# A change to a kernel

A Trainium2 kernel in Tile for eight cores. Each change is traced through the code before it is run; then its result is given, and at the end why.

## The kernel

This version passes the check below.

~~~python
from concourse import mybir
import concourse.bass as bass
from concourse.masks import make_identity
AF = mybir.ActivationFunctionType
OP = mybir.AluOpType
ET = mybir.EngineType
BF = mybir.dt.bfloat16
F32 = mybir.dt.float32
I16 = mybir.dt.int16
GROUPS = [list(range(8))]
CODE_LO = 14209
STEPS = [1024 >> k for k in range(11)]
BIG = 30000.0
W = 64
PIECES = [(0, 512), (512, 1024), (1024, 1536), (1536, 2048)]
def input_shard_spec():
    return {"x": (("core_a", "core_b", "hbm"), None)}
def kernel(tc, ins, outs):
    nc = tc.nc
    pid = nc.partition_id()
    with tc.sbuf_pool(name="sb", bufs=1) as sb, tc.psum_pool(name="ps", bufs=1) as ps:
        with tc.manual_schedule(engines={ET.PE, ET.DVE, ET.Activation, ET.Pool, ET.SP}):
            body(tc, nc, ins, outs[0], pid, sb, ps)
def body(tc, nc, ins, out, pid, sb, ps):
    V, A, P, T = nc.vector, nc.scalar, nc.gpsimd, nc.tensor
    cnt = [0]
    def st(shape, dt, name, tag=None):
        cnt[0] += 1
        nm = "%s_%d" % (name, cnt[0])
        return sb.tile(shape, dt, name=nm, tag=tag or nm)
    def pt(shape, dt, name, bank):
        cnt[0] += 1
        return ps.tile(shape, dt, name="%s_%d" % (name, cnt[0]), offset=2048 * bank)
    def gather(pairs, patterns):
        ctx = tc.collective(replica_groups=GROUPS, shared_outs=[o[:] for o, _ in pairs], sems=len(pairs))
        cc = ctx.__enter__()
        left = [len(pairs)]
        sends = []
        def mk(k):
            def f():
                o, s = pairs[k]
                inc = cc.remote_dma_broadcast_einops(o[:], s, remote_sem=cc.sems[k], repeat=patterns[k])
                cc.wait_inc(cc.sems[k], inc, acquire=[o[:]])
                left[0] -= 1
                if left[0] == 0:
                    ctx.__exit__(None, None, None)
            return f
        return [mk(k) for k in range(len(pairs))]
    xo = st([128, 2, 256], BF, "xo")
    nc.sync.dma_start(out=xo[:], in_=ins["x"].rearrange("(t p) d -> p t d", p=128))
    def loadw(key, k, n, eng, idx=None, dst=None):
        t = dst if dst is not None else st([128, k // 128, n], BF, key)[:]
        s = ins[key] if idx is None else ins[key][idx]
        eng.dma_start(out=t, in_=s.rearrange("(c p) n -> p c n", p=128))
        return t
    w1 = loadw("L0_gnn_W1", 256, 64, A)
    w2 = st([64, 64], BF, "w2")
    A.dma_start(out=w2[:], in_=ins["L0_gnn_W2"][:, :])
    w3 = loadw("L0_gnn_W3", 256, 64, A)
    adjT = st([128, 16, 256], BF, "adjT")
    adjr = [st([128, 2048], BF, "adjr", tag="ta%d" % i) for i in range(2)]
    for i in range(2):
        nc.sync.dma_start(out=adjr[i][:], in_=ins["adj"][bass.ds(pid * 256 + i * 128, 128), :])
    ident = st([128, 128], BF, "ident")
    make_identity(nc, ident[:])
    mhalf = st([128, 2], F32, "mhalf")
    P.memset(mhalf[:], -0.5)
    hall = st([128, 8, 2, 258], BF, "hall")
    kall1 = st([64, 8, 256], BF, "kall1")
    hx = st([128, 2, 258], BF, "hx")
    km1 = st([64, 256], BF, "km1")
    send_k1, send_h = gather([(kall1, km1[:]), (hall, hx[:])], ["R p f -> S p R f", "R p t f -> S p R t f"])
    V.memset(hx[:, :, 256:257], 1.0)
    V.memset(hx[:, :, 257:258], 0.0)
    ones = st([128, 128], BF, "ones")
    V.memset(ones[:], 1.0)
    eshift = st([128, 2, 256], BF, "eshift")
    V.memset(eshift[:], 0.0)
    def warm(n, bank):
        pp = pt([128, 512], F32, "warm", bank)
        for _ in range(n):
            T.matmul(pp[:], ident[:], eshift[:].rearrange("p a b -> p (a b)"), start=True, stop=True)
    warm(4, 5)
    w1T = st([64, 256], BF, "w1T")
    pp = pt([64, 256], BF, "w1Tp", 6)
    for c in range(2):
        T.transpose(pp[:, c * 128:(c + 1) * 128], w1[:, c, :], ident[:])
    A.copy(w1T[:], pp[:])
    w12 = st([128, 2, 64], BF, "w12")
    pp = pt([128, 2, 64], F32, "w12p", 7)
    for c in range(2):
        T.matmul(pp[:, c, :], w1T[:, c * 128:(c + 1) * 128], w2[:], start=True, stop=True)
    A.copy(w12[:], pp[:])
    def rstd(mv, sl, name, n, eps=1e-5):
        rs = st([128, n], F32, name + "rs")
        ve = st([128, n], F32, name + "ve")
        V.tensor_scalar(out=ve[:], in0=mv[:, sl, 1], scalar1=eps, scalar2=None, op0=OP.add)
        P.tensor_tensor(out=rs[:], in0=ve[:], in1=mhalf[:, 0:n], op=OP.pow)
        return rs
    mv0 = st([128, 2, 2], F32, "mv0")
    bs0 = [st([128, 6], F32, "ln0bs") for _ in range(2)]
    rs = [None, None]
    for i in range(2):
        V.bn_stats(out=bs0[i][:], in_=xo[:, i, :])
    for i in range(2):
        V.bn_aggr(out=mv0[:, i, :], in_=bs0[i][:])
    for i in range(2):
        rs[i] = rstd(mv0, slice(i, i + 1), "ln0", 1)
    nident = st([128, 128], BF, "nident")
    V.tensor_scalar(out=nident[:], in0=ident[:], scalar1=-1.0, scalar2=None, op0=OP.mult)
    for i in range(2):
        V.tensor_copy(eshift[:, i, i * 128:(i + 1) * 128], ident[:])
    xm = st([128, 2, 256], F32, "xm")
    for i in range(2):
        V.tensor_scalar(out=xm[:, i, :], in0=xo[:, i, :], scalar1=mv0[:, i, 0:1], scalar2=mv0[:, i, 0:1], op0=OP.max, op1=OP.subtract)
    for i in range(2):
        V.tensor_scalar(out=hx[:, i, 0:256], in0=xm[:, i, :], scalar1=rs[i][:], scalar2=None, op0=OP.mult)
    adp = {}
    def adj_tr(i, hf, c0, c1):
        if c0 == 0:
            adp[i, hf] = pt([128, 8, 128], BF, "adp", 4 + 2 * i + hf)
        pp = adp[i, hf]
        for c in range(c0, c1):
            T.transpose(pp[:, c, :], adjr[i][:, (hf * 8 + c) * 128:(hf * 8 + c + 1) * 128], ident[:])
    def adj_ev(i, hf):
        dst = adjT[:, hf * 8:(hf + 1) * 8, i * 128:(i + 1) * 128]
        if hf == 0:
            A.copy(dst, adp[i, hf][:])
        else:
            V.tensor_copy(dst, adp[i, hf][:])
    warm(2, 5)
    adj_tr(0, 0, 0, 2)
    hT = st([128, 2, 256], BF, "hT")
    for i in range(2):
        isl = slice(i * 128, (i + 1) * 128)
        pp = pt([128, 2, 128], BF, "hTp", 2 + i)
        for c in range(2):
            T.transpose(pp[:, c, :], hx[:, i, c * 128:(c + 1) * 128], ident[:])
        if i == 0:
            A.copy(hT[:, :, isl], pp[:])
        else:
            V.tensor_copy(hT[:, :, isl], pp[:])
    adj_tr(0, 0, 2, 6)
    def qk(srcT, km, name, bk, bq):
        kp = pt([64, 256], F32, name + "kp", bk)
        for c in range(2):
            T.matmul(kp[:], w3[:, c, :], srcT[:, c, :], start=(c == 0), stop=(c == 1))
        qp = pt([64, 256], F32, name + "qp", bq)
        for c in range(2):
            T.matmul(qp[:], w12[:, c, :], srcT[:, c, :], start=(c == 0), stop=(c == 1))
        A.copy(km[:], kp[:])
        qT = st([64, 256], BF, name + "qT")
        V.tensor_copy(qT[:], qp[:])
        return qT
    qT = qk(hT, km1, "s1", 0, 1)
    send_k1()
    send_h()
    adj_tr(0, 0, 6, 8)
    adj_ev(0, 0)
    for i, hf in [(0, 1), (1, 0), (1, 1)]:
        adj_tr(i, hf, 0, 8)
        adj_ev(i, hf)
    maskb = st([128, 16, 256], BF, "maskb")
    def hc(c, lo=0, hi=257):
        return hall[:, c // 2, c % 2, lo:hi]
    adjc = st([128, 16, 256], BF, "adjc")
    V.memset(adjc[:, 0, 0:1], 0.0)
    S = nc.sync
    S.dma_start(out=adjc[:], in_=ins["adj"][:, bass.ds(pid * 256, 256)].rearrange("(c p) d -> p c d", p=128))
    wsa = loadw("L1_gnn_W_sa", 256, 256, S)
    acol = st([128, 2, 2], BF, "acol")
    for n in range(2):
        S.dma_start(out=acol[:, :, n:n + 1], in_=ins["L1_gnn_a_sa"][:, n * 256:(n + 1) * 256].rearrange("a (c p) -> p c a", p=128))
    u3 = st([128, 2, 512], BF, "u3")
    for s in range(2):
        loadw("L0_gnn_U3", 256, 256, S, s, u3[:, :, s * 256:(s + 1) * 256])
    u1 = [loadw("L0_gnn_U1", 256, 256, S, s) for s in range(2)]
    u2 = [loadw("L0_gnn_U2", 256, 256, S, s) for s in range(2)]
    bet = st([128, 256], BF, "bet")
    S.dma_start(out=bet[:], in_=ins["L0_gnn_beta"][:].partition_broadcast(128))
    gam = st([128, 256], BF, "gam")
    S.dma_start(out=gam[:], in_=ins["L0_gnn_gamma"][:].partition_broadcast(128))
    wgb = st([128, 2, 258], BF, "wgb")
    S.dma_start(out=wgb[:, :, 0:256], in_=ins["L1_gnn_W_gcnb"].rearrange("(c p) n -> p c n", p=128))
    wright = st([128, 2, 2], BF, "wright")
    for n, key in enumerate(["L1_gnn_Wa", "L1_gnn_Wb"]):
        S.dma_start(out=wgb[:, :, 256 + n:257 + n], in_=ins[key][:, 0:256].rearrange("a (c p) -> p c a", p=128))
        S.dma_start(out=wright[:, :, n:n + 1], in_=ins[key][:, 256:512].rearrange("a (c p) -> p c a", p=128))
    brow = st([1, 258], BF, "brow")
    S.dma_start(out=brow[:, 0:256], in_=ins["L1_gnn_b_gcnb"][None, :])
    S.dma_start(out=brow[:, 256:257], in_=ins["L1_gnn_ba"][None, :])
    S.dma_start(out=brow[:, 257:258], in_=ins["L1_gnn_bb"][None, :])
    tail_b = [st([128, 2048], BF, "tb") for _ in range(2)]
    tail_a = [st([128, 704], BF, "tA") for i in range(2)]
    jrk = [st([128, 1536], BF, "jr") for _ in range(2)]
    class Search:
        def __init__(s, qT, kall, name, side, before, mid):
            s.name, s.side, s.later = name, side, None
            s.es, s.C9, s.t, s.cd, s.R, s.S, s.acc = ([None] * 2 for _ in range(7))
            nm, big, parts = [None] * 2, [None] * 2, ([(0, 512), (512, 2048)], [(0, 2048)])
            for i in range(2):
                big[i] = [pt([128, hi - lo], F32, name + "big", 4 * i + lo // 512) for lo, hi in parts[i]]
                for k, (lo, hi) in enumerate(parts[i]):
                    for q in range(lo // 512, hi // 512):
                        T.matmul(big[i][k][:, q * 512 - lo:q * 512 - lo + 512], qT[:, i * 128:(i + 1) * 128], kall[:, 2 * q:2 * q + 2, :], start=True, stop=True)
                mx = [st([128, 1], F32, name + "mx") for _ in parts[i]]
                for k in range(len(parts[i])):
                    V.reduce_max(out=mx[k][:], in_=big[i][k][:], axis=mybir.AxisListType.X)
                nm[i] = st([128, 1], F32, name + "nm")
                V.tensor_scalar(out=nm[i][:], in0=mx[0][:], scalar1=mx[-1][:], scalar2=-1.0, op0=OP.max, op1=OP.mult)
                if i == 0:
                    before()
                s.t[i] = st([128, 2], I16, name + "t")
                P.memset(s.t[i][:, 0:1], CODE_LO + STEPS[0])
                P.memset(s.t[i][:, 1:2], CODE_LO + STEPS[0] - 32768)
            for i in range(2):
                s.es[i] = st([128, 2048], BF, name + "e", tag="e%d" % i)
                z = [st([128, 1], F32, name + "z") for _ in parts[i]]
                for k, (lo, hi) in enumerate(parts[i]):
                    A.activation(s.es[i][:, lo:hi], big[i][k][:], AF.Exp, bias=nm[i][:], accum_out=z[k][:])
                s.C9[i] = st([128, 1], F32, name + "C")
                if len(z) == 1:
                    P.tensor_scalar(out=s.C9[i][:], in0=z[0][:], scalar1=0.9, scalar2=None, op0=OP.mult)
                else:
                    P.tensor_scalar(out=s.C9[i][:], in0=z[0][:], scalar1=z[1][:], scalar2=0.9, op0=OP.add, op1=OP.mult)
            mid()
            s.half(0, 0)
        def half(s, n, i, other=None):
            t, e = s.t[i], s.es[i]
            NA = 0 if (n, i) == (0, 0) else {None: 1408, "A": 1344, "V": 1472}[s.later and s.later[1]]
            tp, tn = t[:, 0:1].bitcast(BF), t[:, 1:2].bitcast(BF)
            w = STEPS[n]
            s.R[i] = None
            if NA:
                s.R[i] = st([128, 1], F32, s.name + "R")
                A.activation(jrk[i][:, 0:NA], e[:, 0:NA], AF.Relu, bias=tn, accum_out=s.R[i][:])
                V.tensor_scalar(out=tail_b[i][:, 0:NA], in0=e[:, 0:NA], scalar1=tp, scalar2=tp, op0=OP.is_ge, op1=OP.mult)
            s.cd[i] = st([128, 2], I16, s.name + "cd")
            P.tensor_scalar(out=s.cd[i][:], in0=t[:], scalar1=(-1.0 if w == 1 else -w / 2.0), scalar2=None, op0=OP.add)
            if other is not None:
                s.fin(other, 1 - i)
            s.S[i] = st([128, 1], F32, s.name + "S")
            junk = tail_a[i][:, 0:2048 - NA] if NA else tail_b[i][:]
            V.scalar_tensor_tensor(out=junk, in0=e[:, NA:], scalar=tp, in1=e[:, NA:], op0=OP.is_ge, op1=OP.mult, accum_out=s.S[i][:])
            if NA:
                s.acc[i] = acc = pt([128, W], F32, s.name + "acc", 4 * i)
                na = NA // W
                for c in range(na):
                    T.matmul(acc[:], ident[:], tail_b[i][:, c * W:(c + 1) * W], start=(c == 0), stop=(c == na - 1))
            s.side_step()
        def side_step(s):
            if s.later is not None:
                s.later[0]()
            f = s.side.pop(0) if s.side else None
            s.later = f() if f else None
        def fin(s, n, i):
            w = STEPS[n]
            if s.R[i] is None:
                F, thr = s.S[i], s.C9[i]
            else:
                F = st([128, 1], F32, s.name + "F")
                V.reduce_sum(out=F[:], in_=s.acc[i][:], axis=mybir.AxisListType.X)
                ths = st([128, 1], F32, s.name + "ths")
                P.tensor_tensor(out=ths[:], in0=s.C9[i][:], in1=s.S[i][:], op=OP.subtract)
                thr = st([128, 1], F32, s.name + "thr")
                P.tensor_tensor(out=thr[:], in0=ths[:], in1=s.R[i][:], op=OP.subtract)
            u = st([128, 1], F32, s.name + "u")
            P.tensor_scalar(out=u[:], in0=F[:], scalar1=thr[:], scalar2=float(w), op0=OP.is_ge, op1=OP.mult)
            tn = st([128, 2], I16, s.name + "t")
            P.tensor_tensor(out=tn[:], in0=s.cd[i][:], in1=u[:].to_broadcast([128, 2]), op=OP.add)
            s.t[i] = tn
        def run(s):
            N = len(STEPS)
            s.half(0, 1, 0)
            for n in range(1, N):
                s.half(n, 0, n - 1)
                s.half(n, 1, n)
            s.mask(0, N - 1)
            s.mask(1)
            while s.later is not None or s.side:
                s.side_step()
        def mask(s, i, other=None):
            am = s.am[i] = st([128, 2048], BF, s.name + "am", tag="ta%d" % i)
            def ge(lo, hi):
                V.tensor_scalar(out=tail_b[i][:, lo:hi], in0=s.es[i][:, lo:hi], scalar1=s.t[i][:, 0:1].bitcast(BF), scalar2=None, op0=OP.is_ge)
            ge(0, 512)
            for k, (lo, hi) in enumerate(PIECES):
                if k == 1:
                    ge(512, 2048)
                V.tensor_tensor(out=am[:, lo:hi], in0=tail_b[i][:, lo:hi], in1=s.es[i][:, lo:hi], op=OP.mult)
                if k == 1 and other is not None:
                    s.fin(other, 1 - i)
        am = [None, None]
        def apply(s, rhs, dve_j, post):
            amT = st([128, 16, 256], BF, s.name + "amT", tag="amT")
            accs = [pt([128, 257], F32, s.name + "xap", 4 * i + 3) for i in range(2)]
            def tr(j):
                i, k = divmod(j, 4)
                lo, hi = PIECES[k]
                pp = pt([128, 4, 128], BF, s.name + "tp", (1, 2, 5, 6)[j % 4])
                for c in range(4):
                    T.transpose(pp[:, c, :], s.am[i][:, lo + c * 128:lo + (c + 1) * 128], ident[:])
                dst = amT[:, lo // 128:hi // 128, i * 128:(i + 1) * 128]
                if j == dve_j:
                    V.tensor_copy(dst, pp[:])
                else:
                    A.copy(dst, pp[:])
            def mm(j):
                i, k = divmod(j, 4)
                for c in range(4 * k, 4 * k + 4):
                    T.matmul(accs[i][:], amT[:, c, i * 128:(i + 1) * 128], rhs(c), start=(c == 0), stop=(c == 15))
            warm(2, 0)
            for j in range(3):
                tr(j)
            for j in range(8):
                mm(j)
                if j + 3 < 8:
                    tr(j + 3)
            post(accs)
    y1 = st([128, 2, 256], BF, "y1")
    rc = st([128, 2, 2], F32, "rc")
    wm = st([128, 2, 512], BF, "wm")
    wall = st([128, 8, 2, 512], BF, "wall", tag="wall")
    y1T = st([128, 2, 256], BF, "y1T")
    D = {}
    def y_mm(i, c0, c1):
        def f():
            if c0 == 0:
                D[i] = pt([128, 258], F32, "yp", 2 + 4 * i)
                T.matmul(D[i][:, 0:257], ident[:], hx[:, i, 0:257], start=True, stop=False)
            for c in range(c0, c1):
                T.matmul(D[i][:, 0:257], adjT[:, c, i * 128:(i + 1) * 128], hc(c), start=False, stop=(c == 15))
        return f
    def cs_mm(i):
        def f():
            d = D[i][:, 257:258]
            T.matmul(d, ident[:], ones[:, 0:1], start=True, stop=False)
            for c in range(16):
                T.matmul(d, adjc[:, c, i * 128:(i + 1) * 128], ones[:, 0:1], start=False, stop=(c == 15))
            def ev():
                s = st([128, 2], F32, "rcs")
                V.tensor_scalar(out=s[:], in0=D[i][:, 256:258], scalar1=1e-12, scalar2=None, op0=OP.max)
                V.reciprocal(rc[:, i, :], s[:])
                A.copy(y1[:, i, :], D[i][:, 0:256])
            return ev, "A"
        return f
    def w_scale(i):
        def ev():
            for k in range(2):
                V.tensor_scalar(out=wm[:, i, k * 256:(k + 1) * 256], in0=y1[:, i, :], scalar1=rc[:, i, k:k + 1], scalar2=None, op0=OP.mult)
            if i == 1:
                gather([(wall, wm[:])], ["R p t f -> S p R t f"])[0]()
        return lambda: (ev, "V")
    def warmer(n, bank):
        return lambda: warm(n, bank)
    def y1t():
        pp = pt([128, 2, 256], BF, "y1tp", 7)
        for c in range(2):
            for i in range(2):
                T.transpose(pp[:, c, i * 128:(i + 1) * 128], y1[:, i, c * 128:(c + 1) * 128], ident[:])
        A.copy(y1T[:], pp[:])
    vcol = st([128, 2, 1], BF, "vcol")
    vrep = st([128, 2, 128], BF, "vrep")
    wsaT = st([128, 2, 256], BF, "wsaT")
    arep = st([128, 2, 128], BF, "arep")
    vrb = st([128, 256], BF, "vrb")
    xb = st([128, 2, 256], F32, "xb")
    def before2():
        pp = pt([128, 2, 256], BF, "wsatp", 4)
        for c in range(2):
            for i in range(2):
                T.transpose(pp[:, c, i * 128:(i + 1) * 128], wsa[:, i, c * 128:(c + 1) * 128], ident[:])
        A.copy(wsaT[:], pp[:])
        pp = pt([128, 2], F32, "vp", 5)
        for m in range(2):
            for c in range(2):
                T.matmul(pp[:, m:m + 1], wsaT[:, c, m * 128:(m + 1) * 128], acol[:, c, 0:1], start=(c == 0), stop=(c == 1))
        pr = pt([128, 256], F32, "vrp", 6)
        for c in range(2):
            T.matmul(pr[:], arep[:, c, :], wsaT[:, c, :], start=(c == 0), stop=(c == 1))
        A.copy(vcol[:, :, 0], pp[:])
        A.copy(vrb[:], pr[:])
        for m in range(2):
            P.tensor_copy(vrep[:, m, :], vcol[:, m, :].to_broadcast([128, 128]))
    def misc():
        for c in range(2):
            P.tensor_copy(arep[:, c, :], acol[:, c, 1:2].to_broadcast([128, 128]))
        for i in range(2):
            P.tensor_tensor(out=xb[:, i, :], in0=xo[:, i, :], in1=bet[:], op=OP.add)
    side1 = [None, cs_mm(0), w_scale(0)]
    side1 += [y_mm(1, c, c + 4) for c in (0, 4, 8, 12)] + [cs_mm(1), w_scale(1)] + [None] * 8 + [warmer(2, 2)] * 4
    s1 = Search(qT, kall1, "s1", side1, lambda: warm(4, 7), y_mm(0, 0, 16))
    s1.run()
    vT = st([128, 4, 256], BF, "vT")
    def v_mm(k, c0, c1, bank):
        def f():
            if c0 == 0:
                D["v", k] = pt([128, 256], F32, "vp", bank)
            pp = D["v", k]
            for c in range(c0, c1):
                T.matmul(pp[:], wall[:, c // 2, c % 2, k * 128:(k + 1) * 128], adjT[:, c, :], start=(c == 0), stop=False)
            if c1 == 16:
                for i in range(2):
                    T.matmul(pp[:], wm[:, i, k * 128:(k + 1) * 128], eshift[:, i, :], start=False, stop=(i == 1))
        return f
    def v_ev(k):
        A.copy(vT[:, k, :], D["v", k][:])
    xa1 = st([128, 2, 256], BF, "xa1")
    xaT = st([128, 2, 256], BF, "xaT")
    km2 = st([64, 256], BF, "km2")
    kall2 = st([64, 8, 256], BF, "kall2")
    gx = st([128, 2, 258], BF, "gx")
    V.memset(gx[:, :, 256:257], 1.0)
    V.memset(gx[:, :, 257:258], 0.0)
    gall = st([128, 8, 2, 258], BF, "gall")
    send_k2, send_g = gather([(kall2, km2[:]), (gall, gx[:])], ["R p f -> S p R f", "R p t f -> S p R t f"])
    def res1(accs):
        for i in range(2):
            isl = slice(i * 128, (i + 1) * 128)
            rd = st([128, 1], F32, "rd")
            V.reciprocal(rd[:], accs[i][:, 256:257])
            V.tensor_scalar(out=xa1[:, i, :], in0=accs[i][:, 0:256], scalar1=rd[:], scalar2=None, op0=OP.mult)
            pp = pt([128, 2, 128], BF, "xaTp", 1 + i)
            for c in range(2):
                T.transpose(pp[:, c, :], xa1[:, i, c * 128:(c + 1) * 128], ident[:])
            if i == 0:
                A.copy(xaT[:, :, isl], pp[:])
            else:
                V.tensor_copy(xaT[:, :, isl], pp[:])
    s1.apply(hc, 7, res1)
    qT = qk(xaT, km2, "s2", 5, 6)
    send_k2()
    att = st([128, 2, 256], F32, "att")
    for i in range(2):
        pp = pt([128, 512], F32, "gp", 3 + 4 * i)
        for c in range(2):
            T.matmul(pp[:], xaT[:, c, i * 128:(i + 1) * 128], u3[:, c, :], start=(c == 0), stop=(c == 1))
        V.tensor_copy(gx[:, i, 0:256], pp[:, 256:512])
        A.copy(att[:, i, :], pp[:, 0:256])
    send_g()
    v_mm(0, 0, 16, 4)()
    v_ev(0)
    y1t()
    for g in range(4):
        V.tensor_scalar(out=maskb[:, g * 4:(g + 1) * 4, :], in0=adjT[:, g * 4:(g + 1) * 4, :], scalar1=0.0, scalar2=BIG, op0=OP.is_equal, op1=OP.mult)
    misc()
    zfb = st([128, 2, 256], F32, "zfb")
    for i in range(2):
        P.tensor_tensor(out=zfb[:, i, :], in0=att[:, i, :], in1=hx[:, i, 0:256], op=OP.add)
    def fb(i, k):
        def f():
            pp = pt([128, 256], F32, "fbp", (3 if k == 0 else 2) + 4 * i)
            u = (u1, u2)[k]
            for c in range(2):
                T.matmul(pp[:], y1T[:, c, i * 128:(i + 1) * 128], u[0][:, c, :], start=(c == 0), stop=False)
            for c in range(2):
                T.matmul(pp[:], vT[:, 2 * k + c, i * 128:(i + 1) * 128], u[1][:, c, :], start=False, stop=(c == 1))
            def ev():
                V.scalar_tensor_tensor(out=zfb[:, i, :], in0=pp[:], scalar=rc[:, i, k:k + 1], in1=zfb[:, i, :], op0=OP.mult, op1=OP.add)
            return ev, "V"
        return f
    def v_last(k, bank):
        def f():
            v_mm(k, 12, 16, bank)()
            return (lambda: v_ev(k)), "A"
        return f
    side2 = [lambda: ((lambda: v_ev(1)), "A"), None]
    for k, bank in ((2, 3), (3, 6)):
        side2 += [v_mm(k, c, c + 4, bank) for c in (0, 4, 8)] + [v_last(k, bank)]
    side2 += [None] * 4 + [fb(0, 0), fb(0, 1), fb(1, 0), fb(1, 1)] + [warmer(2, 2)] * 4
    s2 = Search(qT, kall2, "s2", side2, before2, v_mm(1, 0, 16, 2))
    s2.run()
    h2xf = [st([128, 129], F32, "h2x%d" % i) for i in range(2)]
    h2f = [st([128, 8, 129], F32, "h2all%d" % i) for i in range(2)]
    send_h2 = gather([(h2f[i], h2xf[i][:]) for i in range(2)], ["R p f -> S p R f"] * 2)
    h2all = [h2f[i][:].rearrange("p r f -> p (r f)").bitcast(BF).rearrange("p (r f) -> p r f", f=258) for i in range(2)]
    x1 = st([128, 2, 256], F32, "x1")
    yy = st([128, 2, 256], F32, "yy")
    yn = st([128, 2, 256], F32, "yn")
    mv1 = st([128, 2, 2], F32, "mv1")
    mv2 = st([128, 2, 2], F32, "mv2")
    h2T = st([128, 2, 256], BF, "h2T")
    junk = st([128, 256], BF, "junk")
    def res2(accs):
        rd, rs1, rs2, ve = ([st([128, 1], F32, "sm") for _ in range(2)] for _ in range(4))
        bs = [st([128, 6], F32, "bs") for _ in range(2)]
        srp = [st([128, 1], F32, "srp") for _ in range(2)]
        xm = [st([128, 256], F32, "xm2") for _ in range(2)]
        hs = [h2xf[i][:].bitcast(BF) for i in range(2)]
        def pw(i, mv, rs):
            V.tensor_scalar(out=ve[i][:], in0=mv[:, i, 1:2], scalar1=1e-5, scalar2=None, op0=OP.add)
            P.tensor_tensor(out=rs[i][:], in0=ve[i][:], in1=mhalf[:, 0:1], op=OP.pow)
        ops = {
            "r": lambda i: V.reciprocal(rd[i][:], accs[i][:, 256:257]),
            "y": lambda i: V.scalar_tensor_tensor(out=yy[:, i, :], in0=accs[i][:, 0:256], scalar=rd[i][:], in1=zfb[:, i, :], op0=OP.mult, op1=OP.add),
            "b": lambda i: V.bn_stats(out=bs[i][:], in_=yy[:, i, :]),
            "a": lambda i: V.bn_aggr(out=mv1[:, i, :], in_=bs[i][:]),
            "v": lambda i: pw(i, mv1, rs1),
            "n": lambda i: V.scalar_tensor_tensor(out=yn[:, i, :], in0=yy[:, i, :], scalar=mv1[:, i, 0:1], in1=gam[:], op0=OP.subtract, op1=OP.mult),
            "x": lambda i: V.scalar_tensor_tensor(out=x1[:, i, :], in0=yn[:, i, :], scalar=rs1[i][:], in1=xb[:, i, :], op0=OP.mult, op1=OP.add),
            "B": lambda i: V.bn_stats(out=bs[i][:], in_=x1[:, i, :]),
            "A": lambda i: V.bn_aggr(out=mv2[:, i, :], in_=bs[i][:]),
            "V": lambda i: pw(i, mv2, rs2),
            "m": lambda i: V.tensor_scalar(out=xm[i][:], in0=x1[:, i, :], scalar1=mv2[:, i, 0:1], scalar2=mv2[:, i, 0:1], op0=OP.max, op1=OP.subtract),
            "s": lambda i: V.scalar_tensor_tensor(out=junk[:], in0=xm[i][:], scalar=1.0, in1=vrb[:], op0=OP.mult, op1=OP.mult, accum_out=srp[i][:]),
            "h": lambda i: (V.tensor_scalar(out=hs[i][:, 0:256], in0=xm[i][:], scalar1=rs2[i][:], scalar2=None, op0=OP.mult),
                            V.tensor_tensor(out=h2xf[i][:, 128:129], in0=srp[i][:], in1=rs2[i][:], op=OP.mult), send_h2[i]()),
        }
        for o in "r0 y0 b0 a0 v0 n0 x0 r1 B0 y1 A0 b1 V0 a1 m0 v1 s0 h0 n1 x1 B1 A1 V1 m1 s1 h1".split():
            ops[o[0]](int(o[1]))
        for i in range(2):
            warm((8, 6)[i], 6)
            pp = pt([128, 2, 128], BF, "h2Tp", 4 * i)
            for c in range(2):
                T.transpose(pp[:, c, :], hs[i][:, c * 128:(c + 1) * 128], ident[:])
            A.copy(h2T[:, :, i * 128:(i + 1) * 128], pp[:])
    s2.apply(lambda c: gall[:, c // 2, c % 2, 0:257], None, res2)
    oall = [st([128, 8, 256], BF, "oall%d" % i) for i in range(2)]
    om = [st([128, 256], BF, "om%d" % i) for i in range(2)]
    send_o = gather([(oall[i], om[i][:]) for i in range(2)], ["R p f -> S p R f"] * 2)
    slb = st([128, 256], F32, "slb")
    pp = pt([128, 256], F32, "slbp", 1)
    for c in range(2):
        T.matmul(pp[:], vrep[:, c, :], h2T[:, c, :], start=(c == 0), stop=(c == 1))
    A.copy(slb[:], pp[:])
    slp = pt([128, 2], F32, "slp", 2)
    for i in range(2):
        for c in range(2):
            T.matmul(slp[:, i:i + 1], h2T[:, c, i * 128:(i + 1) * 128], vcol[:, c, :], start=(c == 0), stop=(c == 1))
    alpha = st([128, 2], F32, "alpha")
    A.activation(alpha[:], slp[:], AF.Exp, scale=-0.01)
    xh = st([128, 2, 256], F32, "xh")
    zz = st([128, 16, 256], F32, "zz", tag="wall")
    ep = st([128, 16, 256], BF, "ep")
    nsr = [None, None]
    tp = [pt([128, 2, 128], F32, "tTp", 4 + i) for i in range(2)]
    npp = [pt([128, 2, 128], F32, "nTp", 6 + i) for i in range(2)]
    def chunk_ops(i, rs):
        sr = h2f[i][:, :, 128]
        if rs[0] == 0:
            nsr[i] = st([128, 8], F32, "nsr")
            P.tensor_scalar(out=nsr[i][:], in0=sr, scalar1=-0.01, scalar2=None, op0=OP.mult)
        for r in rs:
            c = 2 * r + i
            V.scalar_tensor_tensor(out=zz[:, c, :], in0=slb[:], scalar=h2f[i][:, r, 128:129], in1=maskb[:, c, :], op0=OP.add, op1=OP.max)
            A.activation(ep[:, c, :], zz[:, c, :], AF.Exp, scale=-0.99, bias=nsr[i][:, r:r + 1])
    isls = [slice(0, 128), slice(128, 256)]
    def acc_mm(dst, src, h, i):
        for r in range(8):
            c = 2 * r + h
            for k in range(2):
                T.matmul(dst[i][:, k, :], h2all[h][:, r, k * 128:(k + 1) * 128], src[:, c, isls[i]], start=(h == 0 and r == 0 and k == 0), stop=(h == 1 and r == 7 and k == 1))
    tT = st([128, 2, 256], BF, "tT")
    nT = st([128, 2, 256], BF, "nT")
    dq = pt([128, 2], F32, "dq", 1)
    def n_mm(h, r, i):
        c = 2 * r + h
        for k in range(2):
            T.matmul(npp[i][:, k, :], h2all[h][:, r, k * 128:(k + 1) * 128], ep[:, c, isls[i]], start=(c == 0 and k == 0), stop=(c == 15 and k == 1))
        T.matmul(dq[:, i:i + 1], ep[:, c, isls[i]], ones[:, 0:1], start=(c == 0 and i == 0), stop=(c == 15 and i == 1))
    chunk_ops(0, range(8))
    for i in range(2):
        acc_mm(tp, adjT, 0, i)
    for r in range(4):
        for i in range(2):
            n_mm(0, r, i)
    chunk_ops(1, range(8))
    for i in range(2):
        acc_mm(tp, adjT, 1, i)
    for r in range(4, 8):
        for i in range(2):
            n_mm(0, r, i)
    for i in range(2):
        V.tensor_copy(tT[:, :, isls[i]], tp[i][:])
        P.tensor_scalar(out=xh[:, i, :], in0=x1[:, i, :], scalar1=1.0, scalar2=0.5, op0=OP.mult, op1=OP.add)
    for r in range(8):
        n_mm(1, r, 0)
    A.copy(nT[:, :, isls[0]], npp[0][:])
    xps = [pt([128, 258], F32, "xbp", 2 + i) for i in range(2)]
    for i in range(2):
        xp = xps[i]
        for c in range(2):
            T.matmul(xp[:], tT[:, c, isls[i]], wgb[:, c, :], start=(c == 0), stop=False)
        for c in range(2):
            T.matmul(xp[:, 256:258], h2T[:, c, isls[i]], wright[:, c, :], start=False, stop=False)
        T.matmul(xp[:], ones[0:1, :], brow[:], start=False, stop=True)
    for r in range(8):
        n_mm(1, r, 1)
    gt = st([128, 2, 2], F32, "gt")
    ag = st([128, 2], F32, "ag")
    for i in range(2):
        A.activation(gt[:, i, :], xps[i][:, 256:258], AF.Tanh, scale=0.5)
    P.tensor_scalar(out=gt[:], in0=gt[:], scalar1=0.5, scalar2=0.5, op0=OP.mult, op1=OP.add)
    P.tensor_tensor(out=ag[:], in0=gt[:, :, 0], in1=alpha[:], op=OP.mult)
    A.copy(nT[:, :, isls[1]], npp[1][:])
    aps = [pt([128, 256], F32, "xap2", 4 * i) for i in range(2)]
    for i in range(2):
        for c in range(2):
            T.matmul(aps[i][:], nT[:, c, isls[i]], wsa[:, c, :], start=(c == 0), stop=(c == 1))
    sc = [st([128, 2], F32, "sc") for _ in range(4)]
    t1s = [st([128, 256], F32, "t1") for _ in range(2)]
    for i in range(2):
        V.tensor_scalar(out=t1s[i][:], in0=xps[i][:, 0:256], scalar1=gt[:, i, 1:2], scalar2=None, op0=OP.mult)
    V.tensor_tensor(out=sc[0][:], in0=dq[:], in1=alpha[:], op=OP.mult)
    V.tensor_scalar(out=sc[1][:], in0=sc[0][:], scalar1=1e-5, scalar2=None, op0=OP.add)
    V.reciprocal(sc[2][:], sc[1][:])
    V.tensor_tensor(out=sc[3][:], in0=sc[2][:], in1=ag[:], op=OP.mult)
    for i in range(2):
        V.scalar_tensor_tensor(out=t1s[i][:], in0=aps[i][:], scalar=sc[3][:, i:i + 1], in1=t1s[i][:], op0=OP.mult, op1=OP.add)
        A.activation(t1s[i][:], t1s[i][:], AF.Tanh, scale=0.5)
    for i in range(2):
        V.scalar_tensor_tensor(out=om[i][:], in0=t1s[i][:], scalar=0.5, in1=xh[:, i, :], op0=OP.mult, op1=OP.add)
        send_o[i]()
        nc.sync.dma_start(out=out.rearrange("(r t p) d -> p r t d", r=8, t=2)[:, :, i, :], in_=oall[i][:])
~~~

## The check

Each version is built for the chip and then run in the instruction-level simulator with its race detector on. The run must end, and the outputs must be finite and agree with the reference within bounds. A version can fail by a data race, a semaphore race, a deadlock, NaN or inf, wrong values, a read of memory that it has not written, or a refusal by the build. The simulator fills memory that was never written with NaN and refuses most reads of bytes that still belong to an earlier tile. Tile gives a tile its slot at its first write; tiles of one tag take their slots in the order in which the code first writes them, while other ready work may be reordered; a deadlock over slots is found when the kernel is built.

## Change 1, to the kernel above

~~~diff
--- before.py
+++ after.py
@@ -56,7 +56,9 @@
     w1 = loadw("L0_gnn_W1", 256, 64, A)
     w2 = st([64, 64], BF, "w2")
     A.dma_start(out=w2[:], in_=ins["L0_gnn_W2"][:, :])
-    w3 = loadw("L0_gnn_W3", 256, 64, A)
+    wq3 = st([128, 2, 128], BF, "wq3")
+    w12, w3 = wq3[:, :, 0:64], wq3[:, :, 64:128]
+    loadw("L0_gnn_W3", 256, 64, A, dst=w3)
     adjT = st([128, 16, 256], BF, "adjT")
     adjr = [st([128, 2048], BF, "adjr", tag="ta%d" % i) for i in range(2)]
     for i in range(2):
@@ -69,9 +71,12 @@
     kall1 = st([64, 8, 256], BF, "kall1")
     hx = st([128, 2, 258], BF, "hx")
     km1 = st([64, 256], BF, "km1")
-    send_k1, send_h = gather([(kall1, km1[:]), (hall, hx[:])], ["R p f -> S p R f", "R p t f -> S p R t f"])
+    kq = st([128, 2, 192], BF, "kq")
+    kqall = st([128, 8, 2, 192], BF, "kqall")
+    send_k1, send_h, send_kq = gather([(kall1, km1[:]), (hall, hx[:]), (kqall, kq[:])], ["R p f -> S p R f"] + ["R p t f -> S p R t f"] * 2)
     V.memset(hx[:, :, 256:257], 1.0)
     V.memset(hx[:, :, 257:258], 0.0)
+    V.memset(kq[:, :, 128:192], 1.0)
     ones = st([128, 128], BF, "ones")
     V.memset(ones[:], 1.0)
     eshift = st([128, 2, 256], BF, "eshift")
@@ -86,11 +91,10 @@
     for c in range(2):
         T.transpose(pp[:, c * 128:(c + 1) * 128], w1[:, c, :], ident[:])
     A.copy(w1T[:], pp[:])
-    w12 = st([128, 2, 64], BF, "w12")
     pp = pt([128, 2, 64], F32, "w12p", 7)
     for c in range(2):
         T.matmul(pp[:, c, :], w1T[:, c * 128:(c + 1) * 128], w2[:], start=True, stop=True)
-    A.copy(w12[:], pp[:])
+    A.copy(w12, pp[:])
     def rstd(mv, sl, name, n, eps=1e-5):
         rs = st([128, n], F32, name + "rs")
         ve = st([128, n], F32, name + "ve")
@@ -141,20 +145,23 @@
         else:
             V.tensor_copy(hT[:, :, isl], pp[:])
     adj_tr(0, 0, 2, 6)
-    def qk(srcT, km, name, bk, bq):
-        kp = pt([64, 256], F32, name + "kp", bk)
-        for c in range(2):
-            T.matmul(kp[:], w3[:, c, :], srcT[:, c, :], start=(c == 0), stop=(c == 1))
-        qp = pt([64, 256], F32, name + "qp", bq)
-        for c in range(2):
-            T.matmul(qp[:], w12[:, c, :], srcT[:, c, :], start=(c == 0), stop=(c == 1))
-        A.copy(km[:], kp[:])
-        qT = st([64, 256], BF, name + "qT")
-        V.tensor_copy(qT[:], qp[:])
-        return qT
-    qT = qk(hT, km1, "s1", 0, 1)
+    kp = pt([64, 256], F32, "kp", 0)
+    for c in range(2):
+        T.matmul(kp[:], w3[:, c, :], hT[:, c, :], start=(c == 0), stop=(c == 1))
+    qp = pt([64, 256], F32, "qp", 1)
+    for c in range(2):
+        T.matmul(qp[:], w12[:, c, :], hT[:, c, :], start=(c == 0), stop=(c == 1))
+    A.copy(km1[:], kp[:])
+    qT = st([64, 256], BF, "qT")
+    V.tensor_copy(qT[:], qp[:])
     send_k1()
     send_h()
+    pp = pt([128, 2, 128], F32, "kqp", 2)
+    for i in range(2):
+        for c in range(2):
+            T.matmul(pp[:, i, :], hT[:, c, i * 128:(i + 1) * 128], wq3[:, c, :], start=(c == 0), stop=(c == 1))
+    V.tensor_copy(kq[:, :, 0:128], pp[:])
+    send_kq()
     adj_tr(0, 0, 6, 8)
     adj_ev(0, 0)
     for i, hf in [(0, 1), (1, 0), (1, 1)]:
@@ -191,8 +198,8 @@
     S.dma_start(out=brow[:, 256:257], in_=ins["L1_gnn_ba"][None, :])
     S.dma_start(out=brow[:, 257:258], in_=ins["L1_gnn_bb"][None, :])
     tail_b = [st([128, 2048], BF, "tb") for _ in range(2)]
-    tail_a = [st([128, 704], BF, "tA") for i in range(2)]
-    jrk = [st([128, 1536], BF, "jr") for _ in range(2)]
+    tail_a = [st([128, 768], BF, "tA") for i in range(2)]
+    jrk = [st([128, 1664], BF, "jr") for _ in range(2)]
     class Search:
         def __init__(s, qT, kall, name, side, before, mid):
             s.name, s.side, s.later = name, side, None
@@ -227,7 +234,7 @@
             s.half(0, 0)
         def half(s, n, i, other=None):
             t, e = s.t[i], s.es[i]
-            NA = 0 if (n, i) == (0, 0) else {None: 1408, "A": 1344, "V": 1472}[s.later and s.later[1]]
+            NA = 0 if (n, i) == (0, 0) else {None: 1408, "A": 1280, "V": 1664}[s.later and s.later[1]]
             tp, tn = t[:, 0:1].bitcast(BF), t[:, 1:2].bitcast(BF)
             w = STEPS[n]
             s.R[i] = None
@@ -291,9 +298,8 @@
                 if k == 1 and other is not None:
                     s.fin(other, 1 - i)
         am = [None, None]
-        def apply(s, rhs, dve_j, post):
-            amT = st([128, 16, 256], BF, s.name + "amT", tag="amT")
-            accs = [pt([128, 257], F32, s.name + "xap", 4 * i + 3) for i in range(2)]
+        def apply(s, dve_j, fill, mm1):
+            s.amT = amT = st([128, 16, 256], BF, s.name + "amT", tag="amT")
             def tr(j):
                 i, k = divmod(j, 4)
                 lo, hi = PIECES[k]
@@ -308,15 +314,15 @@
             def mm(j):
                 i, k = divmod(j, 4)
                 for c in range(4 * k, 4 * k + 4):
-                    T.matmul(accs[i][:], amT[:, c, i * 128:(i + 1) * 128], rhs(c), start=(c == 0), stop=(c == 15))
-            warm(2, 0)
-            for j in range(3):
+                    mm1(i, c, amT[:, c, i * 128:(i + 1) * 128])
+            fill[0]()
+            for j in range(2):
                 tr(j)
+            fill[1]()
             for j in range(8):
                 mm(j)
-                if j + 3 < 8:
-                    tr(j + 3)
-            post(accs)
+                if j + 2 < 8:
+                    tr(j + 2)
     y1 = st([128, 2, 256], BF, "y1")
     rc = st([128, 2, 2], F32, "rc")
     wm = st([128, 2, 512], BF, "wm")
@@ -365,17 +371,17 @@
     arep = st([128, 2, 128], BF, "arep")
     vrb = st([128, 256], BF, "vrb")
     xb = st([128, 2, 256], F32, "xb")
-    def before2():
+    def wcalc():
         pp = pt([128, 2, 256], BF, "wsatp", 4)
         for c in range(2):
             for i in range(2):
                 T.transpose(pp[:, c, i * 128:(i + 1) * 128], wsa[:, i, c * 128:(c + 1) * 128], ident[:])
         A.copy(wsaT[:], pp[:])
-        pp = pt([128, 2], F32, "vp", 5)
+        pp = pt([128, 2], F32, "vp", 1)
         for m in range(2):
             for c in range(2):
                 T.matmul(pp[:, m:m + 1], wsaT[:, c, m * 128:(m + 1) * 128], acol[:, c, 0:1], start=(c == 0), stop=(c == 1))
-        pr = pt([128, 256], F32, "vrp", 6)
+        pr = pt([128, 256], F32, "vrp", 2)
         for c in range(2):
             T.matmul(pr[:], arep[:, c, :], wsaT[:, c, :], start=(c == 0), stop=(c == 1))
         A.copy(vcol[:, :, 0], pp[:])
@@ -383,14 +389,8 @@
         for m in range(2):
             P.tensor_copy(vrep[:, m, :], vcol[:, m, :].to_broadcast([128, 128]))
     def misc():
-        for c in range(2):
-            P.tensor_copy(arep[:, c, :], acol[:, c, 1:2].to_broadcast([128, 128]))
         for i in range(2):
             P.tensor_tensor(out=xb[:, i, :], in0=xo[:, i, :], in1=bet[:], op=OP.add)
-    side1 = [None, cs_mm(0), w_scale(0)]
-    side1 += [y_mm(1, c, c + 4) for c in (0, 4, 8, 12)] + [cs_mm(1), w_scale(1)] + [None] * 8 + [warmer(2, 2)] * 4
-    s1 = Search(qT, kall1, "s1", side1, lambda: warm(4, 7), y_mm(0, 0, 16))
-    s1.run()
     vT = st([128, 4, 256], BF, "vT")
     def v_mm(k, c0, c1, bank):
         def f():
@@ -405,8 +405,17 @@
         return f
     def v_ev(k):
         A.copy(vT[:, k, :], D["v", k][:])
-    xa1 = st([128, 2, 256], BF, "xa1")
-    xaT = st([128, 2, 256], BF, "xaT")
+    def v_last(k, bank):
+        def f():
+            v_mm(k, 12, 16, bank)()
+            return (lambda: v_ev(k)), "A"
+        return f
+    def v_side(k, bank):
+        return [v_mm(k, c, c + 4, bank) for c in (0, 4, 8)] + [v_last(k, bank)]
+    side1 = [None, y_mm(0, 12, 16), cs_mm(0), w_scale(0)]
+    side1 += [y_mm(1, c, c + 4) for c in (0, 4, 8, 12)] + [cs_mm(1), w_scale(1)] + [None] * 3 + v_side(0, 2) + v_side(1, 6)
+    s1 = Search(qT, kall1, "s1", side1, lambda: warm(4, 7), y_mm(0, 0, 12))
+    s1.run()
     km2 = st([64, 256], BF, "km2")
     kall2 = st([64, 8, 256], BF, "kall2")
     gx = st([128, 2, 258], BF, "gx")
@@ -414,42 +423,65 @@
     V.memset(gx[:, :, 257:258], 0.0)
     gall = st([128, 8, 2, 258], BF, "gall")
     send_k2, send_g = gather([(kall2, km2[:]), (gall, gx[:])], ["R p f -> S p R f", "R p t f -> S p R t f"])
-    def res1(accs):
-        for i in range(2):
-            isl = slice(i * 128, (i + 1) * 128)
-            rd = st([128, 1], F32, "rd")
-            V.reciprocal(rd[:], accs[i][:, 256:257])
-            V.tensor_scalar(out=xa1[:, i, :], in0=accs[i][:, 0:256], scalar1=rd[:], scalar2=None, op0=OP.mult)
-            pp = pt([128, 2, 128], BF, "xaTp", 1 + i)
-            for c in range(2):
-                T.transpose(pp[:, c, :], xa1[:, i, c * 128:(c + 1) * 128], ident[:])
-            if i == 0:
-                A.copy(xaT[:, :, isl], pp[:])
-            else:
-                V.tensor_copy(xaT[:, :, isl], pp[:])
-    s1.apply(hc, 7, res1)
-    qT = qk(xaT, km2, "s2", 5, 6)
+    kz = [pt([128, 128], F32, "kz", 3 + 4 * i) for i in range(2)]
+    zr = st([64, 256], F32, "zr")
+    def kz_mm(i, c, am):
+        T.matmul(kz[i][:], kqall[:, c // 2, c % 2, 64:192], am, start=(c == 0), stop=(c == 15))
+    s1.apply(7, (lambda: None, lambda: None), kz_mm)
+    for i in range(2):
+        isl = slice(i * 128, (i + 1) * 128)
+        V.reciprocal(zr[:, isl], kz[i][64:128, :])
+        V.tensor_tensor(out=km2[:, isl], in0=kz[i][0:64, :], in1=zr[:, isl], op=OP.mult)
     send_k2()
-    att = st([128, 2, 256], F32, "att")
-    for i in range(2):
-        pp = pt([128, 512], F32, "gp", 3 + 4 * i)
-        for c in range(2):
-            T.matmul(pp[:], xaT[:, c, i * 128:(i + 1) * 128], u3[:, c, :], start=(c == 0), stop=(c == 1))
-        V.tensor_copy(gx[:, i, 0:256], pp[:, 256:512])
-        A.copy(att[:, i, :], pp[:, 0:256])
-    send_g()
-    v_mm(0, 0, 16, 4)()
-    v_ev(0)
+    qp = pt([64, 256], F32, "qp", 0)
+    for c in range(16):
+        T.matmul(qp[:], kqall[:, c // 2, c % 2, 0:64], s1.amT[:, c, :], start=(c == 0), stop=(c == 15))
+    qT = st([64, 256], BF, "qT2")
+    V.tensor_tensor(out=qT[:], in0=qp[:], in1=zr[:], op=OP.mult)
+    for c in range(2):
+        P.tensor_copy(arep[:, c, :], acol[:, c, 1:2].to_broadcast([128, 128]))
+    wcalc()
     y1t()
     for g in range(4):
         V.tensor_scalar(out=maskb[:, g * 4:(g + 1) * 4, :], in0=adjT[:, g * 4:(g + 1) * 4, :], scalar1=0.0, scalar2=BIG, op0=OP.is_equal, op1=OP.mult)
     misc()
     zfb = st([128, 2, 256], F32, "zfb")
-    for i in range(2):
-        P.tensor_tensor(out=zfb[:, i, :], in0=att[:, i, :], in1=hx[:, i, 0:256], op=OP.add)
+    xau = st([128, 2, 256], BF, "xau")
+    xrd = st([128, 2], F32, "xrd")
+    xaT = st([128, 2, 256], BF, "xaT")
+    def xa_mm(i, c0, c1, bank):
+        def f():
+            if c0 == 0:
+                D["xa", i] = pt([128, 257], F32, "xap", bank)
+            pp = D["xa", i]
+            for c in range(c0, c1):
+                T.matmul(pp[:], s1.amT[:, c, i * 128:(i + 1) * 128], hc(c), start=(c == 0), stop=(c == 15))
+            def ev():
+                V.reciprocal(xrd[:, i:i + 1], pp[:, 256:257])
+                A.copy(xau[:, i, :], pp[:, 0:256])
+            return (ev, "A") if c1 == 16 else None
+        return f
+    def xa_t():
+        pp = pt([128, 2, 256], BF, "xaTp", 2)
+        for c in range(2):
+            for i in range(2):
+                T.transpose(pp[:, c, i * 128:(i + 1) * 128], xau[:, i, c * 128:(c + 1) * 128], ident[:])
+        return (lambda: V.tensor_copy(xaT[:], pp[:])), "V"
+    def g_mm(i):
+        def f():
+            pp = pt([128, 512], F32, "gp", 2 + 4 * i)
+            for c in range(2):
+                T.matmul(pp[:], xaT[:, c, i * 128:(i + 1) * 128], u3[:, c, :], start=(c == 0), stop=(c == 1))
+            def ev():
+                V.scalar_tensor_tensor(out=zfb[:, i, :], in0=pp[:, 0:256], scalar=xrd[:, i:i + 1], in1=hx[:, i, 0:256], op0=OP.mult, op1=OP.add)
+                A.activation(gx[:, i, 0:256], pp[:, 256:512], AF.Copy, scale=xrd[:, i:i + 1])
+                if i == 1:
+                    send_g()
+            return ev, "A"
+        return f
     def fb(i, k):
         def f():
-            pp = pt([128, 256], F32, "fbp", (3 if k == 0 else 2) + 4 * i)
+            pp = pt([128, 256], F32, "fbp", (2 + k) if i == 0 else 4 * k)
             u = (u1, u2)[k]
             for c in range(2):
                 T.matmul(pp[:], y1T[:, c, i * 128:(i + 1) * 128], u[0][:, c, :], start=(c == 0), stop=False)
@@ -457,18 +489,17 @@
                 T.matmul(pp[:], vT[:, 2 * k + c, i * 128:(i + 1) * 128], u[1][:, c, :], start=False, stop=(c == 1))
             def ev():
                 V.scalar_tensor_tensor(out=zfb[:, i, :], in0=pp[:], scalar=rc[:, i, k:k + 1], in1=zfb[:, i, :], op0=OP.mult, op1=OP.add)
+            if i == 1:
+                D["fb", k] = ev
+                return None
             return ev, "V"
         return f
-    def v_last(k, bank):
-        def f():
-            v_mm(k, 12, 16, bank)()
-            return (lambda: v_ev(k)), "A"
-        return f
-    side2 = [lambda: ((lambda: v_ev(1)), "A"), None]
-    for k, bank in ((2, 3), (3, 6)):
-        side2 += [v_mm(k, c, c + 4, bank) for c in (0, 4, 8)] + [v_last(k, bank)]
-    side2 += [None] * 4 + [fb(0, 0), fb(0, 1), fb(1, 0), fb(1, 1)] + [warmer(2, 2)] * 4
-    s2 = Search(qT, kall2, "s2", side2, before2, v_mm(1, 0, 16, 2))
+    side2 = [lambda: (lambda: xa0ev[0](), "A")] + [xa_mm(1, c, c + 4, 3) for c in (0, 4, 8, 12)] + [xa_t, g_mm(0), g_mm(1)]
+    side2 += v_side(2, 3) + v_side(3, 6) + [None, fb(0, 0), fb(0, 1)] + [warmer(2, 6)] * 2
+    xa0ev = []
+    def mid2():
+        xa0ev.append(xa_mm(0, 0, 16, 2)()[0])
+    s2 = Search(qT, kall2, "s2", side2, lambda: warm(4, 7), mid2)
     s2.run()
     h2xf = [st([128, 129], F32, "h2x%d" % i) for i in range(2)]
     h2f = [st([128, 8, 129], F32, "h2all%d" % i) for i in range(2)]
@@ -491,6 +522,7 @@
             V.tensor_scalar(out=ve[i][:], in0=mv[:, i, 1:2], scalar1=1e-5, scalar2=None, op0=OP.add)
             P.tensor_tensor(out=rs[i][:], in0=ve[i][:], in1=mhalf[:, 0:1], op=OP.pow)
         ops = {
+            "f": lambda i: D["fb", i](),
             "r": lambda i: V.reciprocal(rd[i][:], accs[i][:, 256:257]),
             "y": lambda i: V.scalar_tensor_tensor(out=yy[:, i, :], in0=accs[i][:, 0:256], scalar=rd[i][:], in1=zfb[:, i, :], op0=OP.mult, op1=OP.add),
             "b": lambda i: V.bn_stats(out=bs[i][:], in_=yy[:, i, :]),
@@ -506,7 +538,7 @@
             "h": lambda i: (V.tensor_scalar(out=hs[i][:, 0:256], in0=xm[i][:], scalar1=rs2[i][:], scalar2=None, op0=OP.mult),
                             V.tensor_tensor(out=h2xf[i][:, 128:129], in0=srp[i][:], in1=rs2[i][:], op=OP.mult), send_h2[i]()),
         }
-        for o in "r0 y0 b0 a0 v0 n0 x0 r1 B0 y1 A0 b1 V0 a1 m0 v1 s0 h0 n1 x1 B1 A1 V1 m1 s1 h1".split():
+        for o in "r0 y0 f0 b0 f1 a0 v0 n0 x0 r1 B0 y1 A0 b1 V0 a1 m0 v1 s0 h0 n1 x1 B1 A1 V1 m1 s1 h1".split():
             ops[o[0]](int(o[1]))
         for i in range(2):
             warm((8, 6)[i], 6)
@@ -514,7 +546,11 @@
             for c in range(2):
                 T.transpose(pp[:, c, :], hs[i][:, c * 128:(c + 1) * 128], ident[:])
             A.copy(h2T[:, :, i * 128:(i + 1) * 128], pp[:])
-    s2.apply(lambda c: gall[:, c // 2, c % 2, 0:257], None, res2)
+    xap = [pt([128, 257], F32, "xap", 4 * i + 3) for i in range(2)]
+    def ga_mm(i, c, am):
+        T.matmul(xap[i][:], am, gall[:, c // 2, c % 2, 0:257], start=(c == 0), stop=(c == 15))
+    s2.apply(None, (fb(1, 0), fb(1, 1)), ga_mm)
+    res2(xap)
     oall = [st([128, 8, 256], BF, "oall%d" % i) for i in range(2)]
     om = [st([128, 256], BF, "om%d" % i) for i in range(2)]
     send_o = gather([(oall[i], om[i][:]) for i in range(2)], ["R p f -> S p R f"] * 2)
~~~

### Trace

**Step 1. Hunks in order.**
- `w12` and `w3` become column halves of one tile `wq3`, loaded through `dst=w3`.
- New `kq` [128,2,192] and `kqall` [128,8,2,192]; the first gather now has three sends.
- `qk` is written inline; a product `kqp` in bank 2 feeds `kq`.
- `tail_a` grows to 768 columns and `jrk` to 1664; NA values become 1280 and 1664.
- `apply` takes `fill` and `mm1`, and runs two transposes ahead.
- `before2` becomes `wcalc` (banks 4, 1, 2). `side1` gains `v_side(0, 2)` and `v_side(1, 6)`.
- `res1` is replaced by `kz` (banks 3, 7), `qp` (bank 0), and `xa_mm`, `xa_t`, `g_mm` in `side2`.
- `fb(1, k)` moves into `s2.apply`, banks 0 and 4, evacuated by "f0" and "f1".

**Step 2. Weights.** Does each half have a writer before its first read? `loadw(..., dst=w3)` fills columns 64:128. `A.copy(w12, pp[:])` fills 0:64 from `[128,2,64]`. The first reads are the `kp` and `qp` products, later in the code. Both are access patterns, so `w3[:, c, :]` is a [128,64] slice.

**Step 3. The product `kqp`.** `lhsT` is `hT[:, c, i*128:(i+1)*128]` and the moving operand is `wq3[:, c, :]`, so each output is 128 nodes by 128 columns, q then k. The i=0 group ends with c=1 before the i=1 group starts with its flag. The second start clears bits in bank 2 but not data, as the Trainium skill's PSUM page says, so slice 0 survives. `hTp` for i=0 also sat in bank 2; its reader `A.copy(hT...)` precedes in code and feeds this very product. `V.tensor_copy(kq[:, :, 0:128], pp[:])` plus the memset of 128:192 covers all 192 columns sent.

**Step 4. The third send.** `left` starts at 3; calls are `send_k1`, `send_h`, `send_kq`, and the last one exits the collective. The patterns list has three entries, the last two of 4-D shape, matching `hall` and `kqall`. The wall gather is opened only in `w_scale(1)`'s `ev`, the next after `s1.run()`, and the h2 gather after `s2.run()`, by which time `send_g` has run. No two contexts overlap.

**Step 5. NA sizes.** For NA=1280 the remainder is 768, equal to `tail_a`; for 1408 it is 640, for 1664 it is 384. `jrk` needs 1664 and has it. Over W=64 these give 20, 22 and 26 chunks, all whole. The sum S + R + F does not depend on where the split lies.

**Step 6. `side1` by index.** Index 0 None, 1 `y_mm(0,12,16)`, 2 `cs_mm(0)`, 3 `w_scale(0)`, 4-7 `y_mm(1,..)`, 8 `cs_mm(1)`, 9 `w_scale(1)`, 10-12 None, 13-16 v0, 17-20 v1. `mid` opens `D[0]` with chunks 0 to 11, and index 1 closes with c=15. Nothing else uses bank 2 in between: the accumulators are in banks 0 and 4. `cs_mm(0)`'s start follows the completed y group, so no sum is lost. `wall` is sent at step 10 and read from step 13. v0 takes bank 2 after `D[0]` was read at step 3; v1 takes bank 6 after `D[1]` was read at step 9. With 22 halves, `v_ev(1)` runs at step 21. `vT`, `v_mm` and `v_last` are defined above the list.

**Step 7. `kz`.** `kqall[..., 64:192]` gives 128 stationary columns: 64 of k and 64 ones. Output partitions 0-63 hold the weighted k, 64-127 the denominator repeated. The two accumulators sit in banks 3 and 7; transposes use 1, 2, 5, 6. At j=0 chunks 0-3 use `tr(0)`, and at j=7 `tr(7)` has been issued at j=5. So each `mm(j)` has its `amT` piece written.

**Step 8. Operand legality.** `V.reciprocal(zr[:, isl], kz[i][64:128, :])` reads PSUM from partition 64 and writes SBUF at 0, both quadrant starts. The next multiply has one PSUM input and one SBUF input, so the one-PSUM-input rule holds. `qT` multiplies `qp` (64 by 256) by `zr`, both halves written by then. Normalising after the linear map equals mapping the normalised rows, apart from rounding.

**Step 9. `wcalc`.** `arep` moved out of `misc`: is it written in time? The two `P.tensor_copy(arep...)` lines stand directly before `wcalc()`. Bank 1's two columns are completed in turn.

**Step 10. `side2`.** `(lambda: xa0ev[0](), "A")` parses as a pair, and the list is filled by `mid2` before `s.half(0, 0)`. Step 1 evacuates xa0 from bank 2. Steps 1-4 build xa1 in bank 3; its `ev` runs at step 5 just before `xa_t`'s transposes, so both halves of `xau` exist. `xaT` is copied at step 6 before `g_mm(0)`. The `zfb` writes come at steps 7 and 8, the v2 group takes bank 3 from step 8, v3 bank 6 from step 12, after `g_mm(1)` was read at step 8. `fb(0,0)` and `fb(0,1)` at 17 and 18 accumulate onto initialised `zfb`. `send_g` precedes `s2.apply`.

**Step 11. Lifetime of `s1.amT`.** The tag "amT" has one slot. Its last reader is `xa_mm(1,12,16)` at step 4; `s2`'s copy is first written in `s2.apply`. No cycle arises.

**Step 12. `fb(1, k)`.** Banks 0 and 4 held the search accumulators, last reduced in `fin` during `half` and `mask(0, N - 1)`. Banks 3, 7 and 1, 2, 5, 6 are the others in use. "f0" and "f1" run before "y1", which reads `zfb[:, 1, :]`; "y0" reads only half 0. `h2Tp` in 0 and 4 follows.

**Step 13. Copy with a pointer scale.** `A.activation(gx..., AF.Copy, scale=xrd[:, i:i + 1])`: the ScalarE page allows a `[128,1]` scale, and `xrd` was written at steps 1 and 5. The bias is left at its default. A builder check on Copy is not printed.

**Step 14. Space, padded to 32 bytes.** Through `qT` 45280; to `jrk` 89440; through the `wall` group 109952; `vcol` to `vT` 116640; `e0`, `e1`, `amT` 133024; 368 search scalars of 32 bytes 144800; `rcs` 144864; `km2` to `gall` 158784; `zr`, `qT2`, `zfb`, `xau`, `xrd`, `xaT` 164448; h2 buffers to `junk` 181536; `res2` 183968; `oall`, `om` 193184; `slb` to `nT` 206592; end tiles 208832. The limit is about 208 KiB, leaving about 4,000 bytes. It fits, though not by much.

**Step 15. Weighing.** No fault was found. The riskiest new access is the late read of `s1.amT` and banks 2/3 inside the second search, closed by the step order `s.later[0]()` before `f()`. Residual risks are the space margin and the Copy with pointer scale. The forecast is a pass.

Verdict before the run: it passes the check (chance of passing: 84 in 100).

### Result

The version passed the check.

## Why change 1 passed

A near version deadlocked:

~~~text
concourse.bass_interp.DeadlockException: Deadlock detected!
Tile s2tp_565_2513 (needed by I-2514, InstMatmult from kernel.py::302) is waiting for a slot of tag 'offset=2048 bytes=2048 bufs=1 align_bytes=32' of pool 'ps' (bufs=1); all of that tag's slots are held by fbp_523_2380.
If the tiles on a line above must be live at the same time, raise bufs= for their tag or give some of them another tag.
If tiles on the same bytes must be live at the same time, give one of them other bytes, for example with offset= or a larger ring window.
Core 0, ins I-2515, InstMatmult from kernel.py::302 deadlocked waiting for instruction I-2514, InstMatmult from kernel.py::302 to start in instruction I-2515
[cut]
~~~

From that version to this one (the hunks that bear on the fault; 6 others are left out):

~~~diff
--- before.py
+++ after.py
@@ -309,13 +315,13 @@
                 i, k = divmod(j, 4)
                 for c in range(4 * k, 4 * k + 4):
-                    T.matmul(accs[i][:], amT[:, c, i * 128:(i + 1) * 128], rhs(c), start=(c == 0), stop=(c == 15))
-            warm(2, 0)
+                    mm1(i, c, amT[:, c, i * 128:(i + 1) * 128])
+            fill[0]()
             for j in range(2):
                 tr(j)
+            fill[1]()
             for j in range(8):
                 mm(j)
                 if j + 2 < 8:
                     tr(j + 2)
-            post(accs)
     y1 = st([128, 2, 256], BF, "y1")
     rc = st([128, 2, 2], F32, "rc")
@@ -420,42 +424,63 @@
     gall = st([128, 8, 2, 258], BF, "gall")
     send_k2, send_g = gather([(kall2, km2[:]), (gall, gx[:])], ["R p f -> S p R f", "R p t f -> S p R t f"])
-    def res1(accs):
-        for i in range(2):
-            isl = slice(i * 128, (i + 1) * 128)
-            rd = st([128, 1], F32, "rd")
-            V.reciprocal(rd[:], accs[i][:, 256:257])
-            V.tensor_scalar(out=xa1[:, i, :], in0=accs[i][:, 0:256], scalar1=rd[:], scalar2=None, op0=OP.mult)
-            pp = pt([128, 2, 128], BF, "xaTp", 1 + i)
-            for c in range(2):
-                T.transpose(pp[:, c, :], xa1[:, i, c * 128:(c + 1) * 128], ident[:])
-            if i == 0:
-                A.copy(xaT[:, :, isl], pp[:])
-            else:
-                V.tensor_copy(xaT[:, :, isl], pp[:])
-    s1.apply(hc, 7, res1)
-    qT = qk(xaT, km2, "s2", 5, 6)
+    kz = [pt([128, 128], F32, "kz", 3 + 4 * i) for i in range(2)]
+    zr = st([64, 256], F32, "zr")
+    def kz_mm(i, c, am):
+        T.matmul(kz[i][:], kqall[:, c // 2, c % 2, 64:192], am, start=(c == 0), stop=(c == 15))
+    s1.apply(7, (lambda: None, lambda: None), kz_mm)
+    for i in range(2):
+        isl = slice(i * 128, (i + 1) * 128)
+        V.reciprocal(zr[:, isl], kz[i][64:128, :])
+        V.tensor_tensor(out=km2[:, isl], in0=kz[i][0:64, :], in1=zr[:, isl], op=OP.mult)
     send_k2()
-    att = st([128, 2, 256], F32, "att")
-    for i in range(2):
-        pp = pt([128, 512], F32, "gp", 3 + 4 * i)
-        for c in range(2):
-            T.matmul(pp[:], xaT[:, c, i * 128:(i + 1) * 128], u3[:, c, :], start=(c == 0), stop=(c == 1))
-        V.tensor_copy(gx[:, i, 0:256], pp[:, 256:512])
-        A.copy(att[:, i, :], pp[:, 0:256])
-    send_g()
+    qp = pt([64, 256], F32, "qp", 0)
+    for c in range(16):
+        T.matmul(qp[:], kqall[:, c // 2, c % 2, 0:64], s1.amT[:, c, :], start=(c == 0), stop=(c == 15))
+    qT = st([64, 256], BF, "qT2")
+    V.tensor_tensor(out=qT[:], in0=qp[:], in1=zr[:], op=OP.mult)
     for c in range(2):
         P.tensor_copy(arep[:, c, :], acol[:, c, 1:2].to_broadcast([128, 128]))
     wcalc()
     y1t()
-    warm(4, 0)
     for g in range(4):
         V.tensor_scalar(out=maskb[:, g * 4:(g + 1) * 4, :], in0=adjT[:, g * 4:(g + 1) * 4, :], scalar1=0.0, scalar2=BIG, op0=OP.is_equal, op1=OP.mult)
     misc()
     zfb = st([128, 2, 256], F32, "zfb")
-    for i in range(2):
-        P.tensor_tensor(out=zfb[:, i, :], in0=att[:, i, :], in1=hx[:, i, 0:256], op=OP.add)
+    xau = st([128, 2, 256], BF, "xau")
+    xrd = st([128, 2], F32, "xrd")
+    xaT = st([128, 2, 256], BF, "xaT")
+    def xa_mm(i, c0, c1, bank):
+        def f():
+            if c0 == 0:
+                D["xa", i] = pt([128, 257], F32, "xap", bank)
+            pp = D["xa", i]
+            for c in range(c0, c1):
+                T.matmul(pp[:], s1.amT[:, c, i * 128:(i + 1) * 128], hc(c), start=(c == 0), stop=(c == 15))
+            def ev():
+                V.reciprocal(xrd[:, i:i + 1], pp[:, 256:257])
+                A.copy(xau[:, i, :], pp[:, 0:256])
+            return (ev, "A") if c1 == 16 else None
+        return f
+    def xa_t():
+        pp = pt([128, 2, 256], BF, "xaTp", 2)
+        for c in range(2):
+            for i in range(2):
+                T.transpose(pp[:, c, i * 128:(i + 1) * 128], xau[:, i, c * 128:(c + 1) * 128], ident[:])
+        return (lambda: V.tensor_copy(xaT[:], pp[:])), "V"
+    def g_mm(i):
+        def f():
+            pp = pt([128, 512], F32, "gp", 2 + 4 * i)
+            for c in range(2):
+                T.matmul(pp[:], xaT[:, c, i * 128:(i + 1) * 128], u3[:, c, :], start=(c == 0), stop=(c == 1))
+            def ev():
+                V.scalar_tensor_tensor(out=zfb[:, i, :], in0=pp[:, 0:256], scalar=xrd[:, i:i + 1], in1=hx[:, i, 0:256], op0=OP.mult, op1=OP.add)
+                A.activation(gx[:, i, 0:256], pp[:, 256:512], AF.Copy, scale=xrd[:, i:i + 1])
+                if i == 1:
+                    send_g()
+            return ev, "A"
+        return f
     def fb(i, k):
         def f():
-            pp = pt([128, 256], F32, "fbp", (2 + k) if i == 0 else 1 + 4 * k)
+            pp = pt([128, 256], F32, "fbp", (2 + k) if i == 0 else 4 * k)
             u = (u1, u2)[k]
             for c in range(2):
@@ -470,7 +495,10 @@
             return ev, "V"
         return f
-    side2 = [None, None] + v_side(3, 6) + [lambda: ((lambda: v_ev(2)), "A")]
-    side2 += [None] * 5 + [fb(0, 0), fb(0, 1)] + [warmer(2, 6)] * 5 + [fb(1, 0), fb(1, 1)]
-    s2 = Search(qT, kall2, "s2", side2, lambda: warm(4, 7), v_mm(2, 0, 16, 2))
+    side2 = [lambda: (lambda: xa0ev[0](), "A")] + [xa_mm(1, c, c + 4, 3) for c in (0, 4, 8, 12)] + [xa_t, g_mm(0), g_mm(1)]
+    side2 += v_side(2, 3) + v_side(3, 6) + [None, fb(0, 0), fb(0, 1)] + [warmer(2, 6)] * 2
+    xa0ev = []
+    def mid2():
+        xa0ev.append(xa_mm(0, 0, 16, 2)()[0])
+    s2 = Search(qT, kall2, "s2", side2, lambda: warm(4, 7), mid2)
     s2.run()
     h2xf = [st([128, 129], F32, "h2x%d" % i) for i in range(2)]
@@ -519,5 +547,9 @@
                 T.transpose(pp[:, c, :], hs[i][:, c * 128:(c + 1) * 128], ident[:])
             A.copy(h2T[:, :, i * 128:(i + 1) * 128], pp[:])
-    s2.apply(lambda c: gall[:, c // 2, c % 2, 0:257], None, res2)
+    xap = [pt([128, 257], F32, "xap", 4 * i + 3) for i in range(2)]
+    def ga_mm(i, c, am):
+        T.matmul(xap[i][:], am, gall[:, c // 2, c % 2, 0:257], start=(c == 0), stop=(c == 15))
+    s2.apply(None, (fb(1, 0), fb(1, 1)), ga_mm)
+    res2(xap)
     oall = [st([128, 8, 256], BF, "oall%d" % i) for i in range(2)]
     om = [st([128, 256], BF, "om%d" % i) for i in range(2)]
~~~

The fragile place is the second-half feedback product. `fb(1, k)` only stores its evacuation (`D["fb", k] = ev`). That reader runs at "f0"/"f1" in `res2`, after every transpose and product of `s2.apply`. So the k=0 tile lives through the whole `apply`, and the k=1 tile from just after its first two transposes. The transposes of `apply` use banks `(1, 2, 5, 6)[j % 4]`, and its sums `xap` use 3 and 7. `fbp` now takes `(2 + k) if i == 0 else 4 * k`, that is banks 0 and 4 for i=1. The search accumulators there were already reduced by `fin`, and `h2Tp` comes after "f1".

The near version had `1 + 4 * k`, banks 1 and 5, with these products at the end of `side2`. The message names `s2tp_565_2513` waiting for `offset=2048` (bank 1), held by `fbp_523_2380`, the k=0 tile. "f0" is traced after "y0" on the Vector queue, "y0" reads the sums of `apply` (`accs` in that version), the sums need the transposes, and the first transpose needs bank 1: a cycle. The named line is a transpose output waiting on its slot.

The deciding rule, from the message and the code, is that a bank with one slot frees only after its tile's last reader, and that reader may not depend on the bank's next tile. Tile found the cycle while building, so no program reached a chip.

The trace in hindsight. The forecast was right. Step 12 decided it: it set banks 0 and 4 apart from `apply`'s 3, 7 and 1, 2, 5, 6, and placed "f0" and "f1" before "y1" and `h2Tp`. It did not trace the cycle that banks 1 and 5 would give, and step 15 ranked the late read of `s1.amT` as riskier.

Recounted: 22 halves per search, 368 search scalars, `side2` indices 17 and 18 for `fb(0, k)`, and 208832 bytes against about 208 KiB, leaving about 4,000.

The pass settles step 13's doubt, since the build accepts `AF.Copy` with a pointer scale, and step 14's margin. Step 13 had left that builder check open because it is not printed.

To carry over. When a PSUM tile's evacuation is deferred past a later phase, list every bank that phase allocates, and check that the tile's bank is not among them if the deferred reader sits behind that phase's results on its queue.
